# Two-layer MSA row mixer: gated pair-biased attention, then banded attention

A Trainium2 kernel in Tile, and a series of changes to it. Each change is traced through the code, then its result is given.

The kernel first loads weights, gathers group-norm statistics of `x` and projects the normalised `z` into the bias tile `bias_sb`. Layer 0 then walks over pairs of rows: `prep` builds queries, keys, gates, values and mask for the next pair as a generator, while `scores`, `values`, `apply_values` and `finish_row` work through 16 row-head items of the current pair. TensorE does projections, scores and transposes into PSUM, VectorE and ScalarE evacuate them and compute the softmax's exponentials and sums, and GpSimd applies the group norms and the mask in SBUF. Layer 0 writes `x1` in DRAM, and layer 1 repeats the scheme with a band of 16 split into three windows per head. Tile slots and the dependencies tracked on each tile order the engines.

## The inputs

The reference program's inputs, by name, type and shape:

~~~text
x: float32 [1, 128, 256, 256]
L0_conv_z: float32 [1, 256, 256, 128]
L0_conv_msa_mask: float32 [1, 128, 256]
L0_conv_ln_m_w: float32 [256]
L0_conv_ln_m_b: float32 [256]
L0_conv_ln_z_w: float32 [128]
L0_conv_ln_z_b: float32 [128]
L0_conv_Wq: float32 [256, 256]
L0_conv_Wk: float32 [256, 256]
L0_conv_Wv: float32 [256, 256]
L0_conv_Wb: float32 [8, 128]
L0_conv_Wg: float32 [256, 256]
L0_conv_bg: float32 [256]
L0_conv_Wo: float32 [256, 256]
L0_conv_bo: float32 [256]
L1_conv_w_in: float32 [768, 256]
L1_conv_b_in: float32 [768]
L1_conv_w_out: float32 [256, 256]
L1_conv_b_out: float32 [256]
~~~

## The kernel

This version passes the check below.

~~~python
import math
from contextlib import ExitStack
import concourse.bass as bass
import concourse.tile as tile
from concourse import mybir
from concourse.masks import make_identity
from concourse._compat import with_exitstack
F32 = mybir.dt.float32
AF = mybir.ActivationFunctionType
ALU = mybir.AluOpType
AX = mybir.AxisListType
PSUM = bass.MemoryType.PSUM
DRAM = bass.MemoryType.DRAM
P = 128
NEG = -1e30
BIG = 3.0e38
def bcast(ap, axis, n):
    ap = ap.unsqueeze(axis)
    shape = list(ap.shape)
    shape[axis] = n
    return ap.broadcast_to(shape)
@with_exitstack
def mixer_kernel(
    ctx: ExitStack,
    tc: tile.TileContext,
    x: bass.AP,
    z: bass.AP,
    mask: bass.AP,
    maskT: bass.AP,
    ln_m_w: bass.AP,
    ln_m_b: bass.AP,
    ln_z_w: bass.AP,
    ln_z_b: bass.AP,
    wqT: bass.AP,
    wkT: bass.AP,
    wvT: bass.AP,
    wbT: bass.AP,
    wgT: bass.AP,
    bg: bass.AP,
    woT: bass.AP,
    bo: bass.AP,
    w_inT: bass.AP,
    b_in: bass.AP,
    w_outT: bass.AP,
    b_out: bass.AP,
    out: bass.AP,
):
    nc = tc.nc
    S, I, C = x.shape
    CZ = z.shape[2]
    H = wbT.shape[1]
    D0 = C // H
    H1, D1, BAND = 4, 64, 16
    G = 32
    GE = C // G
    NB = I // P
    KC = C // P
    NP = S // 2
    N2 = 2 * I
    assert (I, C, CZ, H, D0, NB, KC) == (256, 256, 128, 8, 32, 2, 2)
    QS = 1.0 / math.sqrt(D0)
    QS1 = 1.0 / math.sqrt(D1)
    const = ctx.enter_context(tc.tile_pool(name="const", bufs=1))
    dram = ctx.enter_context(tc.tile_pool(name="dram", bufs=1, space=DRAM))
    ident = const.tile([P, P], F32, name="ident")
    make_identity(nc, ident)
    ones = const.tile([P, P], F32, name="ones")
    nc.vector.memset(ones, 1.0)
    avg = const.tile([P, P], F32, name="avg")
    nc.vector.memset(avg, 1.0 / P)
    mhalf = const.tile([P, 64], F32, name="mhalf")
    nc.vector.memset(mhalf, -0.5)
    def load_chunks(src, n, name):
        t = const.tile([P, src.shape[0] // P, n], F32, name=name)
        nc.sync.dma_start(t, src.rearrange("(k p) n -> p k n", p=P))
        return t
    def load_col(src, name):
        t = const.tile([P, src.shape[0] // P], F32, name=name)
        nc.sync.dma_start(t, src.rearrange("(k p) -> p k", p=P))
        return t
    def load_row(src, name):
        n = src.shape[0]
        t = const.tile([P, n], F32, name=name)
        nc.sync.dma_start(t, src.unsqueeze(0).broadcast_to([P, n]))
        return t
    def gn_stats(src_tile, n, st, j):
        for g in range(G):
            nc.vector.bn_stats(st[:, g, j, :], src_tile[:, :, g * GE : (g + 1) * GE])
    def gn_merge(src_tile, n, run, j, pool):
        if j == 0:
            gn_stats(src_tile, n, run, 0)
            return
        st = pool.tile([P, G, 1, 6], F32, name="gst", tag="gst", bufs=2)
        d = pool.tile([P, G, 2], F32, name="gd", tag="gd", bufs=2)
        d2 = pool.tile([P, G, 2], F32, name="gd2", tag="gd2", bufs=2)
        gn_stats(src_tile, n, st, 0)
        new = st.rearrange("p g a (h f) -> p g (a h) f", f=3)
        old = run.rearrange("p g a (h f) -> p g (a h) f", f=3)
        each = n * GE / 2
        nc.vector.tensor_sub(d, new[:, :, :, 1], old[:, :, :, 1])
        nc.vector.scalar_tensor_tensor(d2, d, each * j / (j + 1), d, ALU.mult, ALU.mult)
        nc.vector.tensor_add(d2, d2, new[:, :, :, 2])
        nc.vector.tensor_add(old[:, :, :, 2], old[:, :, :, 2], d2)
        nc.vector.scalar_tensor_tensor(
            old[:, :, :, 1], d, 1.0 / (j + 1), old[:, :, :, 1], ALU.mult, ALU.add
        )
        nc.vector.tensor_add(old[:, :, :, 0], old[:, :, :, 0], new[:, :, :, 0])
    def gn_finish(st, nj, pool, psum, tag):
        mv = pool.tile([P, G, 2], F32, name=f"mv_{tag}", tag="gn_mv")
        for g in range(G):
            nc.vector.bn_aggr(mv[:, g, :], st[:, g, :, :].rearrange("p a b -> p (a b)"))
        mean_p = pool.tile([P, G], F32, name=f"mean_{tag}", tag="gn_a")
        nc.vector.tensor_copy(mean_p, mv[:, :, 0])
        ps = psum.tile([P, 512], F32, name=f"gps_{tag}", tag="mm")
        nc.tensor.matmul(ps[:, :G], avg, mean_p, start=True, stop=True)
        mu = pool.tile([P, G], F32, name=f"mu_{tag}", tag="gn_b")
        nc.vector.tensor_copy(mu, ps[:, :G])
        d = pool.tile([P, G], F32, name=f"d_{tag}", tag="gn_c")
        nc.vector.tensor_sub(d, mean_p, mu)
        nc.vector.tensor_mul(d, d, d)
        nc.vector.tensor_add(d, d, mv[:, :, 1])
        ps2 = psum.tile([P, 512], F32, name=f"gps2_{tag}", tag="mm")
        nc.tensor.matmul(ps2[:, :G], avg, d, start=True, stop=True)
        rs = pool.tile([P, G], F32, name=f"rs_{tag}", tag="gn_d")
        nc.vector.tensor_scalar_add(rs, ps2[:, :G], 1e-5)
        nc.gpsimd.tensor_tensor(rs, rs, mhalf[:, :G], ALU.pow)
        M = const.tile([P, C], F32, name=f"M_{tag}")
        R = const.tile([P, C], F32, name=f"R_{tag}")
        for dst, src in ((M, mu), (R, rs)):
            nc.vector.tensor_copy(dst.rearrange("p (g e) -> p g e", e=GE), bcast(src, 2, GE))
        return M, R
    def gn_apply(dst, src, M, R):
        n = src.shape[1]
        nc.gpsimd.tensor_tensor(dst, src, bcast(M, 1, n), ALU.subtract)
        nc.gpsimd.tensor_tensor(dst, dst, bcast(R, 1, n), ALU.mult)
    def rows(ap, s0, n):
        return ap[s0 : s0 + n].rearrange("s (b p) c -> p (s b) c", p=P)
    GA = min(16, S)
    bias_sb = const.tile([P, NB, H, I], F32, name="bias_sb")
    wq = load_chunks(wqT, C, "wq")
    wk = load_chunks(wkT, C, "wk")
    wv = load_chunks(wvT, C, "wv")
    wg = load_chunks(wgT, C, "wg")
    wo = load_chunks(woT, C, "wo")
    w_in = load_chunks(w_inT, 3 * C, "w_in")
    w_out = load_chunks(w_outT, C, "w_out")
    wb = const.tile([CZ, H], F32, name="wb")
    nc.sync.dma_start(wb, wbT)
    lnw_c = load_col(ln_m_w, "lnw_c")
    lnb_c = load_col(ln_m_b, "lnb_c")
    lzw_c = load_col(ln_z_w, "lzw_c")
    lzb_c = load_col(ln_z_b, "lzb_c")
    bg_c = load_col(bg, "bg_c")
    bin_c = load_col(b_in[0 : 2 * C], "bin_c")
    bo_r = load_row(bo, "bo_r")
    bv1_r = load_row(b_in[2 * C : 3 * C], "bv1_r")
    bout_r = load_row(b_out, "bout_r")
    mT = const.tile([P, NB, S], F32, name="mT")
    nc.sync.dma_start(mT, maskT.rearrange("(b p) s -> p b s", p=P))
    qb = const.tile([P, KC], F32, name="qb")
    kb = const.tile([P, KC], F32, name="kb")
    vb_r = const.tile([P, C], F32, name="vb_r")
    bz_r = const.tile([P, H], F32, name="bz_r")
    with tc.tile_pool(name="pre", bufs=2) as pre, tc.tile_pool(
        name="pre1", bufs=1
    ) as pre1, tc.tile_pool(name="pre_ps", bufs=2, space=PSUM) as pps:
        lnb_w = pre1.tile([P, KC, P], F32, name="lnb_w")
        for k in range(KC):
            nc.vector.tensor_scalar_mul(lnb_w[:, k, :], ones, lnb_c[:, k : k + 1])
        for w, dst in ((wq, qb), (wk, kb)):
            for m in range(KC):
                ps = pps.tile([P, 512], F32, name="b_ps", tag="mm")
                for k in range(KC):
                    nc.tensor.matmul(
                        ps[:, 0:1], w[:, k, m * P : (m + 1) * P], lnb_c[:, k : k + 1],
                        start=(k == 0), stop=(k == KC - 1),
                    )
                nc.vector.tensor_copy(dst[:, m : m + 1], ps[:, 0:1])
        nc.vector.tensor_scalar_mul(qb, qb, QS)
        ps = pps.tile([P, 512], F32, name="b_ps", tag="mm")
        for k in range(KC):
            nc.tensor.matmul(ps[:, :C], lnb_w[:, k, :], wv[:, k, :], start=(k == 0), stop=(k == KC - 1))
        nc.vector.tensor_copy(vb_r, ps[:, :C])
        lzb_w = pre1.tile([P, P], F32, name="lzb_w")
        nc.vector.tensor_scalar_mul(lzb_w, ones, lzb_c)
        ps = pps.tile([P, 512], F32, name="b_ps", tag="mm")
        nc.tensor.matmul(ps[:, :H], lzb_w, wb, start=True, stop=True)
        nc.vector.tensor_copy(bz_r, ps[:, :H])
        for k in range(KC):
            nc.vector.tensor_scalar(wq[:, k, :], wq[:, k, :], lnw_c[:, k : k + 1], QS, ALU.mult, ALU.mult)
            nc.vector.tensor_scalar_mul(wk[:, k, :], wk[:, k, :], lnw_c[:, k : k + 1])
            nc.vector.tensor_scalar_mul(wv[:, k, :], wv[:, k, :], lnw_c[:, k : k + 1])
            nc.vector.tensor_scalar_mul(w_in[:, k, 0:C], w_in[:, k, 0:C], QS1)
        nc.vector.tensor_scalar_mul(wb, wb, lzw_c)
        nc.vector.tensor_scalar_mul(bin_c[:, 0:KC], bin_c[:, 0:KC], QS1)
        nc.vector.tensor_scalar_mul(bg_c, bg_c, 0.5)
        nc.vector.tensor_scalar_mul(wo.rearrange("p k n -> p (k n)"), wo.rearrange("p k n -> p (k n)"), 0.5)
        nga = S // GA
        st0 = pre1.tile([P, G, nga, 6], F32, name="st0")
        JB = 32
        zjobs = [(b, j) for b in range(NB) for j in range(0, I, JB)]
        def z_front(b, j0):
            zt = pre.tile([P, JB, CZ], F32, name="zt", tag="zt", bufs=3)
            nc.sync.dma_start(zt, z[b * P : (b + 1) * P, j0 : j0 + JB, :])
            st = pre.tile([P, JB, 6], F32, name="zst", tag="zst")
            for j in range(JB):
                nc.vector.bn_stats(st[:, j, :], zt[:, j, :])
            mu = pre.tile([P, JB], F32, name="zmu", tag="zmu")
            df = pre.tile([P, JB], F32, name="zdf", tag="zdf")
            var = pre.tile([P, JB], F32, name="zvar", tag="zvar")
            nc.vector.tensor_add(mu, st[:, :, 1], st[:, :, 4])
            nc.vector.tensor_scalar_mul(mu, mu, 0.5)
            nc.vector.tensor_sub(df, st[:, :, 1], st[:, :, 4])
            nc.vector.scalar_tensor_tensor(df, df, 0.25, df, ALU.mult, ALU.mult)
            nc.vector.tensor_add(var, st[:, :, 2], st[:, :, 5])
            nc.vector.scalar_tensor_tensor(var, var, 1.0 / CZ, df, ALU.mult, ALU.add)
            nc.vector.tensor_scalar_add(var, var, 1e-5)
            nc.gpsimd.tensor_tensor(zt, zt, bcast(mu, 2, CZ), ALU.subtract)
            rs = pre.tile([P, JB], F32, name="zrs", tag="zrs")
            nt = pre.tile([P, JB], F32, name="znt", tag="znt")
            nc.scalar.activation(rs, var, AF.Sqrt)
            nc.vector.reciprocal(rs, rs)
            nc.vector.tensor_mul(nt, rs, rs)
            nc.vector.tensor_mul(nt, nt, var)
            nc.vector.tensor_scalar(nt, nt, -0.5, 1.5, ALU.mult, ALU.add)
            nc.vector.tensor_mul(rs, rs, nt)
            return zt, rs
        def z_back(b, j0, zt, rs):
            ps_b = pps.tile([P, JB, H], F32, name="ps_b", tag="bias")
            def project(q, zT):
                for a in range(4):
                    nc.tensor.matmul(ps_b[:, q * 4 + a, :], zT[:, a, :], wb, start=True, stop=True)
            last = None
            for q in range(JB // 4):
                ps_t = pps.tile([P, 512], F32, name="ps_t", tag="zT", bufs=3)
                for a in range(4):
                    nc.tensor.transpose(ps_t[:, a * P : (a + 1) * P], zt[:, q * 4 + a, :], ident)
                zT = pre.tile([P, 4, P], F32, name="zT", tag="zT", bufs=3)
                nc.scalar.copy(zT.rearrange("p a i -> p (a i)"), ps_t)
                if last is not None:
                    project(*last)
                last = (q, zT)
            project(*last)
            bt = pre.tile([P, JB, H], F32, name="bt", tag="bt")
            nc.vector.tensor_tensor(bt, ps_b, bcast(rs, 2, H), ALU.mult)
            nc.gpsimd.tensor_tensor(
                bias_sb[:, b, :, j0 : j0 + JB].rearrange("p h j -> p j h"), bt, bcast(bz_r, 1, JB), ALU.add
            )
        per = -(-len(zjobs) // nga)
        behind = None
        for j in range(nga):
            xa = pre.tile([P, GA * NB, C], F32, name="xa", tag="xa")
            nc.sync.dma_start(xa, rows(x, j * GA, GA))
            gn_stats(xa, GA * NB, st0, j)
            for job in zjobs[j * per : (j + 1) * per]:
                front = z_front(*job)
                if behind is not None:
                    z_back(*behind)
                behind = (*job, *front)
        z_back(*behind)
        M0, R0 = gn_finish(st0, nga, pre1, pps, "l0")
    GB = min(8, S)
    ngb = S // GB
    HS = 2
    x1 = [dram.tile([GB, I, C], F32, name=f"x1_{j}") for j in range(ngb)]
    st1 = const.tile([P, G, 1, 6], F32, name="st1")
    with tc.tile_pool(name="l0", bufs=2) as sb, tc.tile_pool(
        name="l0s", bufs=4
    ) as sm, tc.tile_pool(name="ps_mm", bufs=2, space=PSUM) as ps_mm, tc.tile_pool(
        name="ps_s", bufs=3, space=PSUM
    ) as ps_s, tc.tile_pool(name="ps_t", bufs=2, space=PSUM) as ps_t, tc.tile_pool(
        name="ps_o", bufs=1, space=PSUM
    ) as ps_o:
        def mm(name):
            return ps_mm.tile([P, 512], F32, name=name, tag="mm")
        def prep(p, d):
            s0 = 2 * p
            xt = sb.tile([P, 2 * NB, C], F32, name="xt", tag="xt")
            nc.sync.dma_start(xt, rows(x, s0, 2))
            mj = sb.tile([P, 2, I], F32, name="mj", tag="mj", bufs=1)
            nc.sync.dma_start(mj, mask[s0 : s0 + 2, :].unsqueeze(0).broadcast_to([P, 2, I]))
            xg = sb.tile([P, 2 * NB, C], F32, name="xg", tag="xg")
            gn_apply(xg, xt, M0, R0)
            nc.gpsimd.tensor_tensor(xt, xt, bcast(bo_r, 1, 2 * NB), ALU.add)
            d["xb"] = xt
            yield
            st = sm.tile([P, 2 * NB, 6], F32, name="lst", tag="lst")
            mv = sm.tile([P, 2 * NB, 2], F32, name="lmv", tag="lmv")
            for t in range(2 * NB):
                nc.vector.bn_stats(st[:, t, :], xg[:, t, :])
            for t in range(2 * NB):
                nc.vector.bn_aggr(mv[:, t, :], st[:, t, :])
            rs = sm.tile([P, 2 * NB], F32, name="lrs", tag="lrs")
            nc.vector.tensor_scalar_add(rs, mv[:, :, 1], 1e-5)
            nc.gpsimd.tensor_tensor(rs, rs, mhalf[:, : 2 * NB], ALU.pow)
            yield
            xn = sb.tile([P, 2 * NB, C], F32, name="xn", tag="xn", bufs=1)
            for t in range(2 * NB):
                nc.vector.tensor_scalar(
                    xn[:, t, :], xg[:, t, :], mv[:, t, 0:1], rs[:, t : t + 1], ALU.subtract, ALU.mult
                )
            yield
            xgT = sb.tile([P, KC, N2], F32, name="xgT", tag="xgT", bufs=1)
            xnT = sb.tile([P, KC, N2], F32, name="xnT", tag="xnT")
            for dst, src in ((xgT, xg), (xnT, xn)):
                for k in range(KC):
                    ps = mm("ps_x")
                    for t in range(2 * NB):
                        nc.tensor.transpose(ps[:, t * P : (t + 1) * P], src[:, t, k * P : (k + 1) * P], ident)
                    nc.scalar.copy(dst[:, k, :], ps)
                    yield
            qT = sb.tile([P, KC, N2], F32, name="qT", tag="qT")
            kT = sb.tile([P, KC, N2], F32, name="kT", tag="kT")
            gT = sb.tile([P, KC, N2], F32, name="gT", tag="gT")
            for w, src, dst, kind in ((wq, xnT, qT, 0), (wk, xnT, kT, 1), (wg, xgT, gT, 2)):
                for m in range(KC):
                    ps = mm("ps_p")
                    for k in range(KC):
                        nc.tensor.matmul(
                            ps, w[:, k, m * P : (m + 1) * P], src[:, k, :], start=(k == 0), stop=(k == KC - 1)
                        )
                    if kind == 0:
                        nc.vector.tensor_scalar_add(dst[:, m, :], ps, qb[:, m : m + 1])
                    elif kind == 1:
                        nc.vector.tensor_scalar_add(dst[:, m, :], ps, kb[:, m : m + 1])
                    else:
                        nc.scalar.activation(dst[:, m, :], ps, AF.Tanh, bias=bg_c[:, m : m + 1], scale=0.5)
                    yield
            v = sb.tile([P, 2, NB, C], F32, name="v", tag="v")
            for r in range(2):
                ps = mm("ps_v")
                for b in range(NB):
                    t = r * NB + b
                    for k in range(KC):
                        nc.tensor.matmul(
                            ps[:, b * C : (b + 1) * C], xnT[:, k, t * P : (t + 1) * P], wv[:, k, :],
                            start=(k == 0), stop=(k == KC - 1),
                        )
                nc.vector.tensor_tensor(
                    v[:, r, :, :], ps.rearrange("p (b c) -> p b c", b=NB), bcast(vb_r, 1, NB), ALU.add
                )
                yield
            am = sb.tile([P, 2, NB, I], F32, name="am", tag="am")
            for r in range(2):
                for b in range(NB):
                    nc.vector.tensor_scalar(
                        am[:, r, b, :], mj[:, r, :], mT[:, b, s0 + r : s0 + r + 1], 0.0, ALU.mult, ALU.is_gt
                    )
            nc.gpsimd.tensor_scalar(am, am, -NEG, NEG, ALU.mult, ALU.add)
            d.update(qT=qT, kT=kT, gT=gT, v=v, am=am)
            yield
        def masked_bias(d, r, c):
            n = H // KC
            bm = sb.tile([P, NB, n, I], F32, name="bm", tag="bm")
            for b in range(NB):
                nc.gpsimd.tensor_tensor(
                    bm[:, b], bias_sb[:, b, c * n : (c + 1) * n, :], bcast(d["am"][:, r, b, :], 1, n), ALU.add
                )
            return bm
        def scores(d, r, hs, row):
            ps, es = {}, {}
            for h in hs:
                ps[h] = ps_s.tile([P, NB, I], F32, name="ps_sc", tag="s")
            for b in range(NB):
                for h in hs:
                    c, q = divmod(h, P // D0)
                    rs = slice(q * D0, (q + 1) * D0)
                    nc.tensor.matmul(
                        ps[h][:, b, :],
                        d["qT"][rs, c, r * I + b * P : r * I + (b + 1) * P],
                        d["kT"][rs, c, r * I : (r + 1) * I],
                        start=True, stop=True,
                    )
            for h in hs:
                q = h % (P // D0)
                t = sm.tile([P, NB, I], F32, name="t", tag="t", bufs=3)
                for b in range(NB):
                    nc.vector.tensor_tensor_reduce(
                        t[:, b, :], ps[h][:, b, :], row["bm"][:, b, q, :], -1.0, BIG, ALU.add, ALU.min,
                        row["nmx"][:, b, h : h + 1],
                    )
                es[h] = sm.tile([P, NB, I], F32, name="e", tag="e", bufs=3)
                for b in range(NB):
                    nc.scalar.activation(
                        es[h][:, b, :], t[:, b, :], AF.Exp, bias=row["nmx"][:, b, h : h + 1], scale=-1.0,
                        accum_out=row["sum"][:, b, h : h + 1],
                    )
            return es
        def values(d, r, h, row, e):
            c, q = divmod(h, P // D0)
            ps = ps_t.tile([P, NB, I], F32, name="ps_pt", tag="t")
            for jc in range(NB):
                for b in range(NB):
                    nc.tensor.transpose(
                        ps[:, jc, b * P : (b + 1) * P], e[:, b, jc * P : (jc + 1) * P], ident
                    )
            eT = sm.tile([P, NB, I], F32, name="eT", tag="eT", bufs=4)
            if h % 2 == 0:
                nc.scalar.copy(eT, ps)
            else:
                nc.vector.tensor_copy(eT, ps)
            return eT
        def apply_values(d, r, h, row, eT):
            c, q = divmod(h, P // D0)
            for jc in range(NB):
                nc.tensor.matmul(
                    row["o"][q * D0 : (q + 1) * D0, c, :],
                    d["v"][:, r, jc, h * D0 : (h + 1) * D0],
                    eT[:, jc, :],
                    start=(jc == 0), stop=(jc == NB - 1),
                )
        def finish_row(d, r, row, xo):
            rc = sm.tile([P, NB, H], F32, name="rc", tag="rc")
            nc.vector.reciprocal(rc, row["sum"])
            re = sb.tile([P, NB, H, D0], F32, name="re", tag="re", bufs=1)
            for b in range(NB):
                nc.gpsimd.tensor_copy(re[:, b], bcast(rc[:, b, :], 2, D0))
            ps = mm("ps_r")
            rv = ps.rearrange("p (c i) -> p c i", c=KC)
            ref = re.rearrange("p b h d -> p b (h d)")
            for c in range(KC):
                for b in range(NB):
                    nc.tensor.transpose(
                        rv[:, c, b * P : (b + 1) * P], ref[:, b, c * P : (c + 1) * P], ident
                    )
            gr = sb.tile([P, KC, I], F32, name="gr", tag="gr", bufs=1)
            nc.vector.scalar_tensor_tensor(
                gr, d["gT"][:, :, r * I : (r + 1) * I], 1.0, rv, ALU.add, ALU.mult
            )
            oT = sb.tile([P, KC, I], F32, name="oT", tag="oT")
            nc.vector.tensor_tensor(oT, row["o"], gr, ALU.mult)
            ps = mm("ps_y")
            for b in range(NB):
                for k in range(KC):
                    nc.tensor.matmul(
                        ps[:, b * C : (b + 1) * C], oT[:, k, b * P : (b + 1) * P], wo[:, k, :],
                        start=(k == 0), stop=(k == KC - 1),
                    )
            nc.vector.tensor_tensor(
                xo, ps.rearrange("p (b c) -> p b c", b=NB), d["xb"][:, r * NB : (r + 1) * NB, :], ALU.add
            )
        d = {}
        for _ in prep(0, d):
            pass
        xo = None
        for p in range(NP):
            nxt = {}
            ahead = prep(p + 1, nxt) if p + 1 < NP else iter(())
            rws = []
            work = [(r, h) for r in range(2) for h in range(H)]
            pend1, pend2 = [], []
            def drain1():
                r_, h_, e_ = pend1.pop(0)
                pend2.append((r_, h_, values(d, r_, h_, rws[r_], e_)))
            def drain2():
                r_, h_, eT_ = pend2.pop(0)
                if h_ == 0:
                    rws[r_]["o"] = ps_o.tile([P, KC, I], F32, name="ps_ov", tag="o")
                apply_values(d, r_, h_, rws[r_], eT_)
                if h_ == H - 1:
                    s = 2 * p + r_
                    finish_row(d, r_, rws[r_], xo[:, (s % GB) * NB : (s % GB + 1) * NB, :])
            if (2 * p) % GB == 0:
                xo = sb.tile([P, GB * NB, C], F32, name="xo", tag="xo")
            for r, h in work:
                if h == 0:
                    rws.append(
                        dict(
                            nmx=sm.tile([P, NB, H], F32, name="nmx", tag="nmx"),
                            sum=sm.tile([P, NB, H], F32, name="sum", tag="sum"),
                        )
                    )
                if h % (H // KC) == 0:
                    rws[r]["bm"] = masked_bias(d, r, h // (H // KC))
                if h % HS == 0:
                    es = scores(d, r, range(h, h + HS), rws[r])
                    pend1.extend((r, h_, es[h_]) for h_ in es)
                next(ahead, None)
                if len(pend1) > HS:
                    drain1()
                if len(pend2) > 1:
                    drain2()
            while pend1:
                drain1()
            while pend2:
                drain2()
            for _ in ahead:
                pass
            if (2 * p + 2) % GB == 0:
                j = (2 * p) // GB
                nc.sync.dma_start(x1[j].rearrange("s (b p) c -> p (s b) c", p=P), xo)
                gn_merge(xo, GB * NB, st1, j, sm)
            d = nxt
        M1, R1 = gn_finish(st1, 1, sb, ps_mm, "l1")
    W = P - BAND
    WM = I - 2 * W
    KM0, KM = W - BAND, WM + 2 * BAND
    bw = const.tile([W, 2, P], F32, name="bw")
    bmid = const.tile([WM, KM], F32, name="bmid")
    nc.gpsimd.memset(bw, 0.0)
    nc.gpsimd.memset(bmid, 0.0)
    def band(t, off, n):
        for sign in (1, -1):
            nc.gpsimd.affine_select(
                out=t, in_=t, compare_op=ALU.is_ge, fill=NEG,
                base=BAND + sign * off, pattern=[[sign, n]], channel_multiplier=-sign,
            )
    band(bw[:, 0, :], 0, P)
    band(bw[:, 1, :], P - (I - W), P)
    band(bmid, KM0 - W, KM)
    with tc.tile_pool(name="l1", bufs=2) as sb, tc.tile_pool(
        name="l1s", bufs=4
    ) as sm, tc.tile_pool(name="ps1_mm", bufs=2, space=PSUM) as ps_mm, tc.tile_pool(
        name="ps1_s", bufs=3, space=PSUM
    ) as ps_s, tc.tile_pool(name="ps1_t", bufs=2, space=PSUM) as ps_t, tc.tile_pool(
        name="ps1_o", bufs=1, space=PSUM
    ) as ps_o:
        def mm1(name):
            return ps_mm.tile([P, 512], F32, name=name, tag="mm")
        def prep1(p, d):
            s0 = 2 * p
            xt = sb.tile([P, 2 * NB, C], F32, name="xt1", tag="xt", bufs=3)
            nc.sync.dma_start(xt, rows(x1[s0 // GB], s0 % GB, 2))
            xg = sb.tile([P, 2 * NB, C], F32, name="xg1", tag="xg")
            gn_apply(xg, xt, M1, R1)
            nc.gpsimd.tensor_tensor(xt, xt, bcast(bout_r, 1, 2 * NB), ALU.add)
            d["xb"] = xt
            yield
            xgT = sb.tile([P, KC, N2], F32, name="xgT1", tag="xgT")
            for k in range(KC):
                ps = mm1("ps_x1")
                for t in range(2 * NB):
                    nc.tensor.transpose(ps[:, t * P : (t + 1) * P], xg[:, t, k * P : (k + 1) * P], ident)
                nc.scalar.copy(xgT[:, k, :], ps)
                yield
            qT = sb.tile([P, KC, N2], F32, name="qT1", tag="qT")
            kT = sb.tile([P, KC, N2], F32, name="kT1", tag="kT")
            for n, dst in ((0, qT), (1, kT)):
                for m in range(KC):
                    ps = mm1("ps_p1")
                    for k in range(KC):
                        nc.tensor.matmul(
                            ps, w_in[:, k, n * C + m * P : n * C + (m + 1) * P], xgT[:, k, :],
                            start=(k == 0), stop=(k == KC - 1),
                        )
                    nc.scalar.activation(
                        dst[:, m, :], ps, AF.Identity, bias=bin_c[:, n * KC + m : n * KC + m + 1]
                    )
                    yield
            v = sb.tile([P, 2, NB, C], F32, name="v1", tag="v")
            vm = sb.tile([KM, 2, C], F32, name="vm1", tag="vm")
            for r in range(2):
                ps = mm1("ps_v1")
                for b in range(NB):
                    t = r * NB + b
                    for k in range(KC):
                        nc.tensor.matmul(
                            ps[:, b * C : (b + 1) * C], xgT[:, k, t * P : (t + 1) * P], w_in[:, k, 2 * C : 3 * C],
                            start=(k == 0), stop=(k == KC - 1),
                        )
                nc.vector.tensor_tensor(
                    v[:, r, :, :], ps.rearrange("p (b c) -> p b c", b=NB), bcast(bv1_r, 1, NB), ALU.add
                )
                yield
            ps = mm1("ps_vm")
            for r in range(2):
                for k in range(KC):
                    nc.tensor.matmul(
                        ps[:KM, r * C : (r + 1) * C], xgT[:, k, r * I + KM0 : r * I + KM0 + KM],
                        w_in[:, k, 2 * C : 3 * C], start=(k == 0), stop=(k == KC - 1),
                    )
            nc.vector.tensor_tensor(
                vm, ps[:KM, :].rearrange("p (r c) -> p r c", r=2), bcast(bv1_r[:KM, :], 1, 2), ALU.add
            )
            d.update(qT=qT, kT=kT, v=v, vm=vm)
            yield
        def scores1(d, r, c):
            e = sm.tile([W, 2, 2, P], F32, name="e1", tag="e", bufs=3)
            em = sm.tile([WM, 2, KM], F32, name="em1", tag="em", bufs=3)
            nmx = sm.tile([W, 2, 2], F32, name="nmx1", tag="nmx")
            nmm = sm.tile([WM, 2], F32, name="nmm1", tag="nmm")
            sm_w = sm.tile([W, 2, 2], F32, name="sum1", tag="sum")
            sm_m = sm.tile([WM, 2], F32, name="summ1", tag="summ")
            for q in range(2):
                rs = slice(q * D1, (q + 1) * D1)
                qh = d["qT"][rs, c, r * I : (r + 1) * I]
                kh = d["kT"][rs, c, r * I : (r + 1) * I]
                ps = ps_s.tile([P, 512], F32, name="ps_sc1", tag="s")
                for w in range(2):
                    q0, k0 = (0, 0) if w == 0 else (I - W, I - P)
                    nc.tensor.matmul(
                        ps[:W, w * P : (w + 1) * P], qh[:, q0 : q0 + W], kh[:, k0 : k0 + P], start=True, stop=True
                    )
                nc.tensor.matmul(
                    ps[:WM, 2 * P : 2 * P + KM], qh[:, W : W + WM], kh[:, KM0 : KM0 + KM], start=True, stop=True
                )
                t = sm.tile([W, 2, P], F32, name="t1", tag="t", bufs=3)
                tm = sm.tile([WM, KM], F32, name="tm1", tag="tm", bufs=3)
                for w in range(2):
                    nc.vector.tensor_tensor_reduce(
                        t[:, w, :], ps[:W, w * P : (w + 1) * P], bw[:, w, :], -1.0, BIG, ALU.add, ALU.min,
                        nmx[:, q, w : w + 1],
                    )
                nc.vector.tensor_tensor_reduce(
                    tm, ps[:WM, 2 * P : 2 * P + KM], bmid, -1.0, BIG, ALU.add, ALU.min, nmm[:, q : q + 1]
                )
                for w in range(2):
                    nc.scalar.activation(
                        e[:, q, w, :], t[:, w, :], AF.Exp, bias=nmx[:, q, w : w + 1], scale=-1.0,
                        accum_out=sm_w[:, q, w : w + 1],
                    )
                nc.scalar.activation(
                    em[:, q, :], tm, AF.Exp, bias=nmm[:, q : q + 1], scale=-1.0, accum_out=sm_m[:, q : q + 1]
                )
            rw = sm.tile([W, 2, 2], F32, name="rw1", tag="rw")
            rm = sm.tile([WM, 2], F32, name="rm1", tag="rm")
            nc.vector.reciprocal(rw, sm_w)
            nc.vector.reciprocal(rm, sm_m)
            nc.gpsimd.tensor_tensor(
                e.rearrange("p q w j -> p (q w) j"), e.rearrange("p q w j -> p (q w) j"),
                bcast(rw.rearrange("p q w -> p (q w)"), 2, P), ALU.mult,
            )
            nc.gpsimd.tensor_tensor(em, em, bcast(rm, 2, KM), ALU.mult)
            return e, em
        def values1(e, em):
            ps = ps_t.tile([P, 512], F32, name="ps_pt1", tag="t")
            for q in range(2):
                for w in range(2):
                    n = (q * 2 + w) * W
                    nc.tensor.transpose(ps[:, n : n + W], e[:, q, w, :], ident[:W, :W])
                n = 4 * W + q * WM
                nc.tensor.transpose(ps[:KM, n : n + WM], em[:, q, :], ident[:WM, :WM])
            eT = sm.tile([P, 2, 2, W], F32, name="eT1", tag="eT", bufs=4)
            emT = sm.tile([KM, 2, WM], F32, name="emT1", tag="emT", bufs=4)
            nc.scalar.copy(eT.rearrange("p q w i -> p (q w i)"), ps[:, : 4 * W])
            nc.vector.tensor_copy(emT.rearrange("p q i -> p (q i)"), ps[:KM, 4 * W : 4 * W + 2 * WM])
            return eT, emT
        def apply1(d, r, c, o, eT, emT):
            for q in range(2):
                hs = slice((2 * c + q) * D1, (2 * c + q + 1) * D1)
                oq = o[q * D1 : (q + 1) * D1, c, :]
                for w in range(2):
                    q0 = 0 if w == 0 else I - W
                    nc.tensor.matmul(oq[:, q0 : q0 + W], d["v"][:, r, w, hs], eT[:, q, w, :], start=True, stop=True)
                nc.tensor.matmul(oq[:, W : W + WM], d["vm"][:, r, hs], emT[:, q, :], start=True, stop=True)
        def finish1(d, r, o, yo):
            oT = sb.tile([P, KC, I], F32, name="oT1", tag="oT")
            nc.vector.tensor_copy(oT, o)
            ps = mm1("ps_y1")
            for b in range(NB):
                for k in range(KC):
                    nc.tensor.matmul(
                        ps[:, b * C : (b + 1) * C], oT[:, k, b * P : (b + 1) * P], w_out[:, k, :],
                        start=(k == 0), stop=(k == KC - 1),
                    )
            nc.vector.tensor_tensor(
                yo[:, r * NB : (r + 1) * NB, :], ps.rearrange("p (b c) -> p b c", b=NB),
                d["xb"][:, r * NB : (r + 1) * NB, :], ALU.add,
            )
        d = {}
        for _ in prep1(0, d):
            pass
        for p in range(NP):
            nxt = {}
            ahead = prep1(p + 1, nxt) if p + 1 < NP else iter(())
            yo = sb.tile([P, 2 * NB, C], F32, name="yo", tag="yo")
            pend1, pend2, os = [], [], {}
            def step1():
                r_, c_, e_ = pend1.pop(0)
                pend2.append((r_, c_, values1(*e_)))
            def step2():
                r_, c_, eT_ = pend2.pop(0)
                if c_ == 0:
                    os[r_] = ps_o.tile([P, KC, I], F32, name="ps_o1", tag="o")
                apply1(d, r_, c_, os[r_], *eT_)
                if c_ == KC - 1:
                    finish1(d, r_, os[r_], yo)
            for r in range(2):
                for c in range(KC):
                    pend1.append((r, c, scores1(d, r, c)))
                    for _ in range(3):
                        next(ahead, None)
                    if len(pend1) > 1:
                        step1()
                    if len(pend2) > 1:
                        step2()
            while pend1:
                step1()
            while pend2:
                step2()
            for _ in ahead:
                pass
            nc.sync.dma_start(rows(out, 2 * p, 2), yo)
            d = nxt
def kernel(**inputs):
    import numpy as _np
    import concourse.bacc as _bacc
    import concourse.tile as _tile
    from concourse import mybir as _mybir
    from concourse.bass_utils import run_bass_kernel_spmd as _run
    def laid(name, *how):
        a = _np.asarray(inputs[name])
        if how:
            a = how[0](a)
        return _np.ascontiguousarray(a)
    t = lambda a: a.T
    first = lambda a: a[0]
    x_shape = tuple(inputs["x"].shape)
    given = [
        ("x", laid("x", first)),
        ("z", laid("L0_conv_z", first)),
        ("mask", laid("L0_conv_msa_mask", first)),
        ("maskT", laid("L0_conv_msa_mask", lambda a: a[0].T)),
        ("ln_m_w", laid("L0_conv_ln_m_w")),
        ("ln_m_b", laid("L0_conv_ln_m_b")),
        ("ln_z_w", laid("L0_conv_ln_z_w")),
        ("ln_z_b", laid("L0_conv_ln_z_b")),
        ("wqT", laid("L0_conv_Wq", t)),
        ("wkT", laid("L0_conv_Wk", t)),
        ("wvT", laid("L0_conv_Wv", t)),
        ("wbT", laid("L0_conv_Wb", t)),
        ("wgT", laid("L0_conv_Wg", t)),
        ("bg", laid("L0_conv_bg")),
        ("woT", laid("L0_conv_Wo", t)),
        ("bo", laid("L0_conv_bo")),
        ("w_inT", laid("L1_conv_w_in", t)),
        ("b_in", laid("L1_conv_b_in")),
        ("w_outT", laid("L1_conv_w_out", t)),
        ("b_out", laid("L1_conv_b_out")),
    ]
    nc = _bacc.Bacc("TRN2", target_bir_lowering=False, num_devices=1)
    arrays, args = {}, []
    for name, a in given:
        arrays[f"in_{name}_dram"] = a
        args.append(
            nc.dram_tensor(f"in_{name}_dram", a.shape, _mybir.dt.from_np(a.dtype), kind="ExternalInput").ap()
        )
    args.append(nc.dram_tensor("out_0_dram", x_shape[1:], _mybir.dt.float32, kind="ExternalOutput").ap())
    with _tile.TileContext(nc) as tc:
        mixer_kernel(tc, *args)
    r = _run(nc, [arrays], core_ids=[0])
    return r.results[0]["out_0_dram"].reshape(x_shape)
~~~

## The check

Each version is built for the chip and then run in the instruction-level simulator with its race detector on. The run must end, and the outputs must be finite and agree with the reference within bounds. A version can fail by a data race (a PSUM bank conflict among them), a semaphore race, a deadlock, NaN or inf, wrong values, a read of memory that it has not written, or a refusal by the build. The simulator fills memory that was never written with NaN and refuses most reads of bytes that still belong to an earlier tile. Tile gives a tile its slot at its first write; tiles of one tag take their slots in the order in which the code first writes them, while other ready work may be reordered; a deadlock over slots is found when the kernel is built.

## Change 1, to the kernel above

This one passes the check and is taken as given; a later change starts from it.

~~~diff
--- before.py
+++ after.py
@@ -386,8 +386,7 @@
                         accum_out=row["sum"][:, b, h : h + 1],
                     )
             return es
-        def values(d, r, h, row, e):
-            c, q = divmod(h, P // D0)
+        def values(h, e):
             ps = ps_t.tile([P, NB, I], F32, name="ps_pt", tag="t")
             for jc in range(NB):
                 for b in range(NB):
@@ -451,7 +450,7 @@
             pend1, pend2 = [], []
             def drain1():
                 r_, h_, e_ = pend1.pop(0)
-                pend2.append((r_, h_, values(d, r_, h_, rws[r_], e_)))
+                pend2.append((r_, h_, values(h_, e_)))
             def drain2():
                 r_, h_, eT_ = pend2.pop(0)
                 if h_ == 0:
~~~

## Change 2, on top of change 1

~~~diff
--- before.py
+++ after.py
@@ -580,19 +580,18 @@
             nmm = sm.tile([WM, 2], F32, name="nmm1", tag="nmm")
             sm_w = sm.tile([W, 2, 2], F32, name="sum1", tag="sum")
             sm_m = sm.tile([WM, 2], F32, name="summ1", tag="summ")
-            for q in range(2):
-                rs = slice(q * D1, (q + 1) * D1)
-                qh = d["qT"][rs, c, r * I : (r + 1) * I]
-                kh = d["kT"][rs, c, r * I : (r + 1) * I]
-                ps = ps_s.tile([P, 512], F32, name="ps_sc1", tag="s")
-                for w in range(2):
-                    q0, k0 = (0, 0) if w == 0 else (I - W, I - P)
+            wins = ((0, W, 0, P, 0), (I - W, W, I - P, P, P), (W, WM, KM0, KM, 2 * P))
+            pss = [ps_s.tile([P, 512], F32, name="ps_sc1", tag="s") for _ in range(2)]
+            for q0, nq, k0, nk, at in wins:
+                for q in range(2):
+                    rs = slice(q * D1, (q + 1) * D1)
                     nc.tensor.matmul(
-                        ps[:W, w * P : (w + 1) * P], qh[:, q0 : q0 + W], kh[:, k0 : k0 + P], start=True, stop=True
-                    )
-                nc.tensor.matmul(
-                    ps[:WM, 2 * P : 2 * P + KM], qh[:, W : W + WM], kh[:, KM0 : KM0 + KM], start=True, stop=True
-                )
+                        pss[q][:nq, at : at + nk],
+                        d["qT"][rs, c, r * I + q0 : r * I + q0 + nq],
+                        d["kT"][rs, c, r * I + k0 : r * I + k0 + nk],
+                        start=True, stop=True,
+                    )
+            for q, ps in enumerate(pss):
                 t = sm.tile([W, 2, P], F32, name="t1", tag="t", bufs=3)
                 tm = sm.tile([WM, KM], F32, name="tm1", tag="tm", bufs=3)
                 for w in range(2):
~~~

The change takes both `ps_sc1` tiles first in `scores1` and issues the score matmuls window by window, alternating the two heads, before the reductions. Two things are to be checked: whether the slots of tag `s` in `ps_s` suffice with two tiles open at once, and whether the entries of `wins` write exactly the rows and columns that the later `tensor_tensor_reduce` calls read.

Each `scores1` call opens two tiles of tag `s`, each `[P, 512]` F32, which is 2 KiB or one PSUM bank, and `ps_s` has three slots. The first matmul gives `pss[0]` its slot and the second gives `pss[1]` its own. `pss[0]` is released after its three `tensor_tensor_reduce` reads. Those need its three matmuls and a slot each of `t`, `tm`, `nmx` and `nmm`, which the `Exp` calls of earlier heads free. The next call's second tile waits for that release, and the release waits for nothing in the next call. Three slots suffice, and the four pools take 2 + 3 + 2 + 1 = 8 banks.

With `W` = 112, `WM` = 32, `KM0` = 96 and `KM` = 64, `wins` writes rows 0–111 at columns 0–127 and 128–255, and rows 0–31 at columns 256–319. The reductions read exactly these ranges. Every matmul is a complete group, and the Trainium skill's page "PSUM — Partial Sum Buffer" says that a starting matmul clears status bits and not data, so earlier windows survive. The two heads write separate banks.

Verdict: it passes the check.

Result: the version passed the check.

## Change 3, on top of change 2

~~~diff
--- before.py
+++ after.py
@@ -422,7 +422,7 @@
                     nc.tensor.transpose(
                         rv[:, c, b * P : (b + 1) * P], ref[:, b, c * P : (c + 1) * P], ident
                     )
-            gr = sb.tile([P, KC, I], F32, name="gr", tag="gr", bufs=1)
+            gr = sb.tile([P, KC, I], F32, name="gr", tag="gr")
             nc.vector.scalar_tensor_tensor(
                 gr, d["gT"][:, :, r * I : (r + 1) * I], 1.0, rv, ALU.add, ALU.mult
             )
~~~

The change removes `bufs=1` from `gr` in `finish_row`, so that the tile takes the two slots of its pool `l0`. Two things are to be checked: whether each `gr` is fully written and then read by the multiply into `oT` before its slot is reused, and whether the pools `const`, `l0` and `l0s` together fit in an SBUF partition.

One `nc.vector.scalar_tensor_tensor` writes the whole `[P, KC, I]` of `gr`, and one `nc.vector.tensor_tensor(oT, row["o"], gr, ALU.mult)` is its only reader. `finish_row` runs once per row, so with two slots the third `gr` takes the first one's slot, and its write waits until the multiply two rows back has released it. No call keeps `gr` after that multiply, so each tile is whole when read and free when reused.

Slots are rounded up to 32 bytes per partition. Without `mT`, `const` holds 47,168 bytes, of which `bias_sb` and the seven weight tiles are 34,816. `l0` was 131.5 KiB, and the second `gr` slot of 2 KiB makes it 133.5 KiB, or 136,704 bytes. `l0s` holds 24,448 bytes. The sum is 208,320 of the about 208 KiB that remain beside the descriptor scratch. `S` adds only `mT`, at 8 bytes a row, and the remaining bytes, about 4,500, hold about 560 rows. The three pools fit at every `S` up to about that depth.

Verdict: it passes the check.

Result: the version passed the check.

## Change 4, on top of change 2

~~~diff
--- before.py
+++ after.py
@@ -294,13 +294,13 @@
             nc.vector.tensor_scalar_add(rs, mv[:, :, 1], 1e-5)
             nc.gpsimd.tensor_tensor(rs, rs, mhalf[:, : 2 * NB], ALU.pow)
             yield
-            xn = sb.tile([P, 2 * NB, C], F32, name="xn", tag="xn", bufs=1)
+            xn = sb.tile([P, 2 * NB, C], F32, name="xn", tag="xn")
             for t in range(2 * NB):
                 nc.vector.tensor_scalar(
                     xn[:, t, :], xg[:, t, :], mv[:, t, 0:1], rs[:, t : t + 1], ALU.subtract, ALU.mult
                 )
             yield
-            xgT = sb.tile([P, KC, N2], F32, name="xgT", tag="xgT", bufs=1)
+            xgT = sb.tile([P, KC, N2], F32, name="xgT", tag="xgT")
             xnT = sb.tile([P, KC, N2], F32, name="xnT", tag="xnT")
             for dst, src in ((xgT, xg), (xnT, xn)):
                 for k in range(KC):
~~~

The change removes `bufs=1` from `xn` and `xgT` in `prep`, so that each takes the two slots of its pool `l0`. Two things are to be checked: whether each `xn` and `xgT` keeps its contents until the transposes and the `wg` matmuls have read it, and whether the pools `const`, `l0` and `l0s` together fit in an SBUF partition.

Four `tensor_scalar` calls write `xn` and eight transposes read it. Two `nc.scalar.copy` calls write `xgT` and the four `wg` matmuls read it. `prep` opens one of each per pair of rows, so with two slots the third pair's first write waits for the release of the first pair's tile, which follows its last reader. The contents are kept as long as they are needed.

Each of these tiles is 4 KiB per partition. In `l0`, ten tags of 4 KiB with two slots (`xt`, `xg`, `xn`, `xgT`, `xnT`, `qT`, `kT`, `gT`, `v`, `am`) take 80 KiB. `xo` takes 32, `bm` 16, `oT` 4, `mj`, `re` and `gr` 2 each, and the `gn_` tags 1.5: 139.5 KiB, or 142,848 bytes.

`const` holds 47,168 bytes before `mT`. The Trainium skill's page "SBUF — State Buffer" leaves about 208 KiB, 212,992 bytes. That leaves 22,976 for `l0s`. Its `t`, `e` and `eT` take 20,480, its six small tags (`lst`, `lmv`, `lrs`, `rc`, `nmx`, `sum`) 1,408, and `gst`, `gd` and `gd2`, which `gn_merge` opens once `S` is above 8, another 2,560: 24,448 in all. So for any `S` above 8 `l0s` does not fit, whatever `mT` adds.

Verdict: the build refuses it.

Result: the version was refused by the build.

~~~text
ValueError: Not enough space for pool "l0s" with 23.875 kb per partition, max_allocated=0 in MemoryType.SB. There was 21.28125 kb per partition left
  Pool allocated at kernel.py:267
  line 738, in kernel: mixer_kernel(tc, *args)
~~~

## Change 5, to the kernel above

~~~diff
--- before.py
+++ after.py
@@ -394,7 +394,7 @@
                     nc.tensor.transpose(
                         ps[:, jc, b * P : (b + 1) * P], e[:, b, jc * P : (jc + 1) * P], ident
                     )
-            eT = sm.tile([P, NB, I], F32, name="eT", tag="eT", bufs=4)
+            eT = sm.tile([P, NB, I], F32, name="eT", tag="eT", bufs=6)
             if h % 2 == 0:
                 nc.scalar.copy(eT, ps)
             else:
@@ -412,7 +412,7 @@
         def finish_row(d, r, row, xo):
             rc = sm.tile([P, NB, H], F32, name="rc", tag="rc")
             nc.vector.reciprocal(rc, row["sum"])
-            re = sb.tile([P, NB, H, D0], F32, name="re", tag="re", bufs=1)
+            re = sb.tile([P, NB, H, D0], F32, name="re", tag="re")
             for b in range(NB):
                 nc.gpsimd.tensor_copy(re[:, b], bcast(rc[:, b, :], 2, D0))
             ps = mm("ps_r")
@@ -423,7 +423,7 @@
                     nc.tensor.transpose(
                         rv[:, c, b * P : (b + 1) * P], ref[:, b, c * P : (c + 1) * P], ident
                     )
-            gr = sb.tile([P, KC, I], F32, name="gr", tag="gr", bufs=1)
+            gr = sb.tile([P, KC, I], F32, name="gr", tag="gr")
             nc.vector.scalar_tensor_tensor(
                 gr, d["gT"][:, :, r * I : (r + 1) * I], 1.0, rv, ALU.add, ALU.mult
             )
~~~

The change raises `eT` in `values` from four slots to six and gives `re` and `gr` in `finish_row` the two slots of their pool. Two things are to be checked: whether every `eT`, `re` and `gr` is read by its last consumer before its slot is reused, and whether the pools `const`, `l0` and `l0s` together fit in an SBUF partition.

`eT` is written whole by one copy in `values` and read by the two matmuls of `apply_values`. `pend2` holds at most two entries inside the loop over `work` and three in the drain after it, so six slots cover every queued tile. `re` is last read by four transposes and `gr` by the multiply into `oT`, both inside the same `finish_row`. A reused slot waits for those reads, so contents are safe.

The extra slots are paid in SBUF. `eT` is `[P, NB, I]` F32, 2 KiB, so `l0s` grows by 4 KiB: `t` and `e` 6,144 bytes each, `eT` 12,288, `gst`, `gd` and `gd2` (opened once `S` is above 8) 2,560, and the six small tags 1,408, in all 28,544. `re` and `gr` add 2 KiB each to the 131.5 KiB of `l0`, giving 135.5 KiB, or 138,752 bytes.

`const` stays open throughout and holds 47,168 bytes before `mT`. Of the roughly 208 KiB (212,992 bytes) that the Trainium skill's page "SBUF — State Buffer" calls usable, 27,072 remain when `l0s` is placed. That is 1,472 too few, and `mT` only widens the gap, so the build cannot place `l0s`.

Verdict: the build refuses it.

Result: the version was refused by the build.

~~~text
ValueError: Not enough space for pool "l0s" with 27.875 kb per partition, max_allocated=0 in MemoryType.SB. There was 25.28125 kb per partition left
  Pool allocated at kernel.py:267
  line 740, in kernel: mixer_kernel(tc, *args)
~~~
